# A change to a kernel

A Trainium2 kernel in raw Bass. Each change is traced through the code before it is run; then its result is given, and at the end why.

## The inputs

From the reference program:

~~~python
kernel_name = 'mk_conv_attn_hybrid_d2_conv_nchw128_r2_04ec46'
~~~

The reference program's inputs, by name, type and shape:

~~~text
x: float32 [8, 64, 32, 32]
L0_conv_offset_w: float32 [18, 64, 3, 3]
L0_conv_offset_b: float32 [18]
L0_conv_weight: float32 [64, 64, 3, 3]
L0_conv_bias: float32 [64]
L1_attn_w_q: float32 [1024, 64]
L1_attn_w_k: float32 [1024, 64]
L1_attn_w_v: float32 [1024, 64]
L1_attn_w_o: float32 [64, 1024]
L1_ffn_sigma: float32 [16]
L1_ffn_phi: float32 [2048, 16]
L1_ffn_M_u: float32 [4, 3, 64, 64]
L1_ffn_M_phi_plus: float32 [4, 16, 64, 64]
L1_ffn_M_phi_minus: float32 [4, 16, 64, 64]
L1_ffn_log_weights: float32 [4]
L1_ffn_gumbel: float32 [4]
~~~

## The kernel

This version passes the check below. Parts that the changes do not touch are left out, as marked.

~~~python
# ... lines 1 to 10 stand in the diff
AX = mybir.AxisListType
P = 128
B, C, H, W = 8, 64, 32, 32
S = H * W
G = B // 2
NT = S // P
K2 = 9
HP = H + 2
PIX = HP * HP
NCH = -(-PIX // P)
FRONT = HP + 1
HEADS, E = 16, 64
NPAIR = HEADS // 2
KF = 16
NSC = 4
# ... lines 26 to 31 stand in the diff
    def __call__(self, ins):
        self.n += 1
        ins.then_inc(self.sem, 1)
        self.eng.wait_ge(self.sem, self.base + self.n)
def wait_apart(eng, sem, value, apart):
    eng.wait_ge(sem, value)
    eng.sem_inc(apart, 1)
def open_memory(nc, ctx, stage):
    def sb(name, shape, dt=F32):
        return ctx.enter_context(nc.sbuf_tensor(f"{stage}_{name}", shape, dt))
    def ps(name, shape, dt=F32):
        return ctx.enter_context(nc.psum_tensor(f"{stage}_{name}", shape, dt))
    def sem(name):
        return ctx.enter_context(nc.semaphore(f"{stage}_{name}"))
    return sb, ps, sem
def offsets_stage(nc, m, d):
    with ExitStack() as ctx:
        sb, ps, sem = open_memory(nc, ctx, "offsets")
        pair_avg = sb("pair_avg", [P, P])
        offw = sb("offw", [P, K2, 36])
        offb = sb("offb", [36, 1])
        base = sb("base", [P, NT, 2, 18])
        rowbase = sb("rowbase", [P, 4 * NT * 2 * K2])
# ... lines 55 to 64 left out
        at = sb("at", [P, NT, 2, K2, 2])
# ... lines 66 to 76 left out
        s_const = sem("const")
        s_w = sem("w")
        s_zero = sem("zero")
        s_dve = sem("dve")
        s_apart = sem("apart")
# ... lines 82 to 86 left out
        s_conv = sem("conv")
# ... lines 88 to 97 left out
            def _(dve):
                dve.memset(xpad[:, :, :], 0.0).then_inc(s_zero, 1)
                dve.memset(offw[:, :, :], 0.0).then_inc(s_zero, 1)
                dve.memset(zrow[:, :], 0.0).then_inc(s_zero, 1)
                dve.sem_inc(s_pixps, 3)
                dve.sem_inc(s_loop, 1)
                dve.sem_inc(s_offread, 1)
                dve.sem_inc(s_offS, 1)
                dve.sem_inc(s_pixT, 3)
# ... lines 107 to 256 left out
def deform_stage(nc, m, d):
    with ExitStack() as ctx:
        sb, ps, sem = open_memory(nc, ctx, "deform")
        convw = sb("convw", [P, 5, C])
# ... lines 261 to 268 left out
        s_w = sem("w")
# ... lines 270 to 273 left out
        s_dve = sem("dve")
        s_apart = sem("apart")
# ... lines 276 to 283 left out
            def _(dve):
                dve.memset(smpT[:, :, 4, :], 1.0).then_inc(s_ones, 1)
                dve.sem_inc(s_gfree[0], 1)
                dve.sem_inc(s_gfree[1], 1)
                dve.sem_inc(s_smpT, 2)
                dve.sem_inc(s_evac, 2)
                dve.sem_inc(s_res, 2)
                dve.sem_inc(s_out, 2)
        with nc.Block() as block:
            @block.sync
            def _(sp):
                sp.dma_start(convw[:, 0:4, :], d.convw[0:512].rearrange("(k p) o -> p k o", p=P)).then_inc(s_w, 16)
                sp.dma_start(convw[0:64, 4, :], d.convw[512:576]).then_inc(s_w, 16)
                sp.dma_start(convw[64:65, 4, :], d.convb).then_inc(s_w, 16)
                sp.wait_ge(s_w, 48)
# ... lines 299 to 330 left out
            def _(pe):
                pe.wait_ge(s_w, 48)
                with pe.Fori(0, G * NT) as it:
                    for r in range(2):
# ... lines 335 to 343 left out
                        pe.wait_ge(s_xs, it + 1)
# ... lines 345 to 351 left out
            def _(act):
                with act.Fori(0, G) as g:
                    with act.Fori(0, NT) as t:
                        it = g * NT + t
                        act.wait_ge(s_res, 2 * it + 2)
                        act.activation(xs[:, :], m.X[:, g, bass.ds(t * P, P)], ACT.Copy).then_inc(s_xs, 1)
                        for r in range(2):
# ... lines 359 to 362 left out
                            act.activation(smpT[0:C, r, 4, :], psT[0:C, r, 1, 0:P], ACT.Copy).then_inc(s_evac, 1)
                        for r in range(2):
                            n = it * 2 + r
                            act.wait_ge(s_res, n + 3)
                            act.activation(m.T[:, g * 2 + (r + 1), t, :], psR[:, r, 0:C], ACT.Copy).then_inc(s_out, 1)
def norm_stage(nc, m, d):
    with ExitStack() as ctx:
        sb, ps, sem = open_memory(nc, ctx, "norm")
        stats = sb("stats", [P, NT, 6])
        mv = sb("mv", [P, NT, 2])
        var = sb("var", [P, NT])
# ... lines 374 to 380 stand in the diff
        s_zero = sem("zero")
        s_var = sem("var")
        s_std = sem("std")
# ... lines 384 to 394 stand in the diff
                    for t in range(NT):
                        ins = dve.bn_stats(stats[:, t, :], m.T[:, b + 1, t, :])
                    step(ins)
                    dve.sem_inc(s_apart, 1)
                    for t in range(NT):
                        ins = dve.bn_aggr(mv[:, t, :], stats[:, t, :])
                    step(ins)
                    step(dve.tensor_scalar(var[:, :], mv[:, :, 1], LN_EPS, None, ALU.add))
                    dve.sem_inc(s_var, 1)
                    dve.wait_ge(s_std, b + 1)
                    step(dve.reciprocal(rstd[:, :], std[:, :]))
                    for t in range(NT):
# ... lines 407 to 420 stand in the diff
                with pe.Fori(0, B) as b:
                    wait_apart(pe, s_xn, b + 1, s_apart)
                    for t in range(NT):
                        ins = pe.transpose(psX[0:C, t // 4, (t % 4) * P:(t % 4) * P + P], xn[:, t, :], m.ident[:, :])
                    ins.then_inc(s_xnT, 1)
# ... lines 426 to 701 stand in the diff
        sb, ps, sem = open_memory(nc, ctx, "spectral")
        mix = sb("mix", [P, KF, NSC, 2, P])
        mixu = sb("mixu", [P, NSC, 3, P])
        s_w = sem("w")
        s_zero = sem("zero")
        s_dve = sem("dve")
        s_apart = sem("apart")
        s_sq = sem("sq")
        s_ex = sem("ex")
        with ExitStack() as pre:
# ... lines 712 to 714 left out
            mu = sbp("mu", [P, NSC, 3, C])
            part = sbp("part", [P, KF, C])
# ... lines 717 to 729 left out
            with nc.Block() as block:
                @block.sync
                def _(sp):
                    for h in range(2):
                        rows = slice(C * h, C * h + C)
                        sp.dma_start(mp[rows].rearrange("p i k e -> p (i k) e"), d.mpp.rearrange("i k d e -> d (i k) e")).then_inc(s_w, 16)
                        sp.dma_start(mm[rows].rearrange("p i k e -> p (i k) e"), d.mpm.rearrange("i k d e -> d (i k) e")).then_inc(s_w, 16)
                        sp.dma_start(mu[rows].rearrange("p i k e -> p (i k) e"), d.mu.rearrange("i k d e -> d (i k) e")).then_inc(s_w, 16)
# ... lines 738 to 742 left out
                def _(pool):
                    pool.memset(mix[:, :, :, :, :], 0.0).then_inc(s_zero, 1)
                    pool.memset(mixu[:, :, :, :], 0.0).then_inc(s_zero, 1)
                @block.scalar
                def _(act):
                    act.wait_ge(s_w, 16 * 9)
                    act.activation(sig4[:, :], sig[:, :], ACT.Sqrt).then_inc(s_sq, 1)
                    act.wait_ge(s_sq, 1)
                    act.activation(sig[:, :], sig4[:, :], ACT.Sqrt).then_inc(s_sq, 1)
                    act.wait_ge(s_ex, 1)
                    act.activation(soft[:, :], lw[:, :], ACT.Exp).then_inc(s_sq, 1)
# ... lines 754 to 798 left out
        perm = sb("perm", [P, 2, 2, P])
# ... lines 800 to 807 left out
        up = sb("up", [P, 2, 4, P])
# ... lines 809 to 814 left out
        s_perm = sem("perm")
# ... lines 816 to 823 left out
        s_up = sem("up")
        s_tz = [sem("tz0"), sem("tz1")]
        s_full = sem("full")
# ... lines 827 to 833 left out
            def _(sp):
                sp.dma_start(perm[:, :, :, :], d.perm).then_inc(s_perm, 16)
                sp.wait_ge(s_perm, 16)
            @block.vector
            def _(dve):
                dve.memset(uT[:, 0:2], 0.0).then_inc(s_zero, 1)
                dve.sem_inc(s_full, 8)
                dve.sem_inc(s_ea, 2)
                dve.sem_inc(s_ed, 2)
                dve.sem_inc(s_mix, 2)
                dve.sem_inc(s_fin, 2)
        with nc.Block() as block:
# ... lines 846 to 860 left out
            def _(pool):
                with pool.Fori(0, G) as g:
                    pool.wait_ge(s_mix, KF * g + 2)
                    for b in range(2):
                        ins = pool.tensor_copy(traw[:, :, b, :], m.T[:, 2 * g + (1 + b), :, :])
                    ins.then_inc(s_traw, 1)
# ... lines 867 to 930 left out
            def _(act):
                with act.Fori(0, G) as g:
# ... lines 933 to 935 left out
                    act.activation(uT[:, 2:2 + S], psU[:, :, :].rearrange("p a n -> p (a n)"), ACT.Copy).then_inc(s_uT, 1)
                    act.wait_ge(s_upps, g + 1)
                    act.activation(up[:, :, :, :].rearrange("p a b n -> p (a b n)"),
                                   psU[:, :, :].rearrange("p a n -> p (a n)"), ACT.Copy).then_inc(s_up, 1)
                    copies(act, g, 0, s_ea)
                    act.wait_ge(s_mix, KF * g + KF + 2)
                    act.activation(fin[:, :, 0], acc[:, 0, :], ACT.Copy).then_inc(s_fin, 1)
            @block.vector
            def _(dve):
                N = 4
                with dve.Fori(0, G) as g:
# ... lines 947 to 951 left out
                    dve.sem_inc(s_apart, 1)
# ... lines 953 to 957 left out
                    dve.sem_inc(s_var, 1)
                    dve.wait_ge(s_std, g + 1)
                    step(dve.reciprocal(rstd[:, :, :], std[:, :, :]))
                    for t in range(NT):
                        for b in range(2):
                            ins = dve.tensor_scalar(un[:, t, b, :], m.T[:, 2 * g + (1 + b), t, :], mv[:, t, b, 0:1],
                                                    rstd[:, t, b:b + 1], ALU.subtract, ALU.mult)
                    ins.then_inc(s_un, 1)
                    copies(dve, g, 1, s_ed)
# ... lines 967 to 977 stand in the diff
        m.T = sb("T", [P, B + 1, NT, C])
        with ExitStack() as conv:
            sbc, _, _ = open_memory(nc, conv, "conv")
            m.X = sbc("X", [P, G, S])
            m.Wc = sbc("Wc", [P, G, NT, 2, K2, 4])
# ... lines 983 to 990 stand in the diff
    p = np.arange(P)
    n = np.arange(NT)[None, :] * P + p[:, None]
    tap = np.arange(K2)
    base = np.zeros((P, NT, 2, K2, 2), f)
    base[..., 0] = (n // W - 1)[:, :, None, None] + (tap // 3)[None, None, None, :]
    base[..., 1] = (n % W - 1)[:, :, None, None] + (tap % 3)[None, None, None, :]
    image = 2 * np.arange(G)[:, None, None, None] + np.arange(2)[None, None, :, None]
    rowbase = np.broadcast_to((FRONT + image * PIX + HP + 1).astype(f), (G, NT, 2, K2)).reshape(1, -1)
    angle = np.power(10000.0, 2.0 * np.arange(E // 2) / E).astype(f)
    theta = (np.arange(S, dtype=f)[:, None] * angle[None, :]).astype(np.float64)
    cos = np.cos(theta).astype(f).T
    sin = np.sin(theta).astype(f).T
    feat = np.arange(P) % E
    sign = np.where(feat % 2 == 0, -1, 1).astype(f)[:, None]
    perm = np.zeros((P, 2, 2, P), f)
    for par in range(2):
        tok = 2 * np.arange(P) + par
        perm[tok % P, par, tok // P, P - 1 - np.arange(P)] = 1
    masks = np.zeros((P, 2, P), f)
    masks[:, 0] = np.where(p[None, :] > p[:, None], MASKED, 0)
    masks[:, 1] = np.where(p[:, None] > p[None, :], MASKED, 0)
    return dict(
        pair_avg=np.where(p[:, None] // 2 == p[None, :] // 2, 0.5, 0).astype(f),
        base=base.reshape(P, NT, 2, 18), rowbase=np.repeat(rowbase, P, 0), ident=np.eye(P, dtype=f),
        cos=np.ascontiguousarray(cos[feat // 2]), sin=np.ascontiguousarray(sign * sin[feat // 2]), perm=perm, masks=masks)
def layouts(i):
    t = np.ascontiguousarray
    def heads(w):
        return w.T.reshape(C, NPAIR, P)
    def swapped(w):
        return w.reshape(-1, 2, C)[:, ::-1].reshape(-1, C)
    wq, wk, wv = i["L1_attn_w_q"], i["L1_attn_w_k"], i["L1_attn_w_v"]
    phi = i["L1_ffn_phi"][:S].reshape(HB, 2, KF).transpose(2, 1, 0)
    return dict(
        x=i["x"],
        offw=t(i["L0_conv_offset_w"].reshape(18, C, K2).transpose(1, 2, 0)),
# ... lines 1027 to 1033 stand in the diff
        phi=t(np.pad(phi, ((0, 0), (0, 0), (P, 0)))))
def kernel(**inputs):
    import concourse.bacc as bacc
    from concourse.bass_utils import run_bass_kernel_spmd
    arrays = layouts({k: np.asarray(v) for k, v in inputs.items()})
# ... lines 1039 to 1045 left out
~~~

## The check

Each version is built for the chip and then run in the instruction-level simulator with its race detector on. The run must end, and the outputs must be finite and agree with the reference within bounds. A version can fail by a data race, a semaphore race, a deadlock, NaN or inf, wrong values, a read of memory that it has not written, or a refusal by the build. The simulator fills memory that was never written with NaN and refuses most reads of bytes that still belong to an earlier tile.

## Change 1, to the kernel above

~~~diff
--- before.py
+++ after.py
@@ -1,10 +1,10 @@
 from contextlib import ExitStack
-from types import SimpleNamespace
 import numpy as np
 import concourse.bass as bass
 from concourse import mybir
 F32 = mybir.dt.float32
 BF16 = mybir.dt.bfloat16
+F32R = mybir.dt.float32r
 I32 = mybir.dt.int32
 ALU = mybir.AluOpType
 ACT = mybir.ActivationFunctionType
@@ -26,6 +26,8 @@
 HB = 512
 MASKED = -1.0e30
 GN_EPS, LN_EPS = 1e-5, 1e-5
+class Names:
+    pass
 class Chain:
     def __init__(self, eng, sem, base=0):
         self.eng, self.sem, self.base, self.n = eng, sem, base, 0
@@ -374,7 +376,7 @@
         std = sb("std", [P, NT])
         rstd = sb("rstd", [P, NT])
         xn = sb("xn", [P, NT, C])
-        xT = sb("xT", [C, S])
+        xT = sb("xT", [P, S], F32R)
         psX = ps("psX", [P, 2, HB])
         s_dve = sem("dve")
         s_apart = sem("apart")
@@ -384,11 +386,21 @@
         s_xn = sem("xn")
         s_xnT = sem("xnT")
         s_xT = sem("xT")
+        s_xh = sem("xh")
+        s_w = sem("w")
+        s_wh = sem("wh")
+        s_wst = sem("wst")
+        wf = sb("wf", [P, NPAIR, 5 * P])
+        ws = sb("ws", [P, 2, NPAIR, 5 * P], F32R)
         s_st = sem("st")
         with nc.Block() as block:
             @block.vector
             def _(dve):
                 dve.memset(m.T[:, 0, :, :], 0.0).then_inc(s_zero, 1)
+                dve.wait_ge(s_w, 32)
+                dve.tensor_copy(ws[:, 0, :, :], wf[:, :, :]).then_inc(s_wh, 1)
+                dve.wait_ge(s_wh, 1)
+                dve.tensor_tensor(ws[:, 1, :, :], wf[:, :, :], ws[:, 0, :, :].bitcast(F32), ALU.subtract).then_inc(s_wh, 1)
                 N = 4
                 with dve.Fori(0, B) as b:
                     step = Chain(dve, s_dve, b * N)
@@ -407,14 +419,17 @@
                         ins = dve.tensor_scalar(xn[:, t, :], m.T[:, b + 1, t, :], mv[:, t, 0:1], rstd[:, t:t + 1],
                                                 ALU.subtract, ALU.mult)
                     ins.then_inc(s_xn, 1)
-                    dve.wait_ge(s_xnT, b + 1)
+                    dve.wait_ge(s_xh, b + 1)
+                    dve.tensor_tensor(xT[C:P, :].rearrange("p (a n) -> p a n", a=2), psX[0:C, :, :],
+                                      xT[0:C, :].bitcast(F32).rearrange("p (a n) -> p a n", a=2),
+                                      ALU.subtract).then_inc(s_xT, 1)
             @block.scalar
             def _(act):
                 with act.Fori(0, B) as b:
                     act.wait_ge(s_var, b + 1)
                     act.activation(std[:, :], var[:, :], ACT.Sqrt).then_inc(s_std, 1)
                     act.wait_ge(s_xnT, b + 1)
-                    act.activation(xT[:, :].rearrange("p (a n) -> p a n", a=2), psX[0:C, :, :], ACT.Copy).then_inc(s_xT, 1)
+                    act.activation(xT[0:C, :].rearrange("p (a n) -> p a n", a=2), psX[0:C, :, :], ACT.Copy).then_inc(s_xh, 1)
                     act.wait_ge(s_st, 32 * b + 32)
             @block.tensor
             def _(pe):
@@ -426,276 +441,375 @@
                     pe.wait_ge(s_xT, b + 1)
             @block.sync
             def _(sp):
+                for h in range(2):
+                    sp.dma_start(wf[C * h:C * h + C], d.w5.rearrange("g p n -> p g n")).then_inc(s_w, 16)
+                sp.wait_ge(s_wh, 2)
+                for h in range(2):
+                    sp.dma_start(d.wsplit[:, :, h, :].rearrange("g p n -> p g n"), ws[:, h, :, :].bitcast(F32)).then_inc(s_wst, 16)
+                sp.wait_ge(s_wst, 32)
                 with sp.Fori(0, B) as b:
                     sp.wait_ge(s_xT, b + 1)
-                    sp.dma_start(d.xn[b], xT[:, :]).then_inc(s_st, 16)
-                    sp.dma_start(d.xn[b + 1], xT[:, :]).then_inc(s_st, 16)
+                    sp.dma_start(d.xn[b], xT[:, :].bitcast(F32)).then_inc(s_st, 16)
+                    sp.dma_start(d.xn[b + 1], xT[:, :].bitcast(F32)).then_inc(s_st, 16)
                 sp.wait_ge(s_st, 32 * B)
 UNITS = {
-    0: [[("max", 7), ("max", 6)], [("max", 5), ("max", 4), ("yT",)], [("max", 3), ("max", 2), ("max", 1), ("out",)],
-        [("max", 0), ("row",), ("rope", 0, 0)], [("rope", 0, 1)], [("rope", 1, 0)], [("rope", 1, 1)], [("v",)]],
-    1: [[("max", 7)], [("max", 6)], [("max", 5)], [("max", 4)], [("max", 3), ("max", 2)], [("max", 1), ("max", 0)],
-        [("row",)], []],
+    0: [[("max", 7), ("max", 6)], [("max", 5), ("max", 4)], [("max", 3), ("max", 2), ("max", 1)],
+        [("out",), ("max", 0), ("rope", 0)], [("row",), ("rope", 1)], [("rope", 2)], [("rope", 3)], [("v", 0), ("v", 1)]],
+    1: [[("max", 7)], [("max", 6)], [("max", 5)], [("max", 4), ("out",)], [("max", 3), ("max", 2)],
+        [("max", 1), ("max", 0)], [("row",)], []],
 }
-FIRST = [("rope", 0, 0), ("rope", 0, 1), ("rope", 1, 0), ("rope", 1, 1), ("v",)] + [("max", i) for i in range(7, -1, -1)] + [("row",)]
 BODY_HEADS = 4
-ORDER = [(h, j, u) for h in range(BODY_HEADS) for j in range(NT) for u in UNITS[h % 2][j]]
-NU = len(ORDER)
-V_AT = {h: ORDER.index((h, NT - 1, ("v",))) for h in (0, 2)}
-ROW_AT = [[i for i, (hh, _, u) in enumerate(ORDER) if u == ("row",)][h - 1] - (NU if h == 0 else 0) for h in range(BODY_HEADS)]
+SLOTS = 3
+ORDER = [(h, j, u) for h in range(BODY_HEADS) for j in range(NT) for u in [("S", j)] + UNITS[h % 2][j]]
+AHEAD = [(2, 7, ("rope", r)) for r in range(4)] + [(2, 7, ("v", 0)), (2, 7, ("v", 1))] + \
+        [(3, 7, ("max", i)) for i in range(NT - 1, -1, -1)] + [(3, 7, ("row",))]
+N_BODY, N_AHEAD = len(ORDER), len(AHEAD)
+assert N_BODY % SLOTS == 0
+BY_ACT = ("S", "row")
+def reads_before(units, n, by_act):
+    return sum((u[0] in BY_ACT) == by_act for _, _, u in units[:n])
+ACT_AHEAD, DVE_AHEAD = reads_before(AHEAD, N_AHEAD, True), reads_before(AHEAD, N_AHEAD, False)
+ACT_BODY, DVE_BODY = reads_before(ORDER, N_BODY, True), reads_before(ORDER, N_BODY, False)
+def spread(width):
+    lead = HB - width // 2 if width > HB else 0
+    return lead, [(0, width // 2), (width // 2, width)] if width > HB else [(0, width)]
+def places(kind):
+    return [i for i, (_, _, u) in enumerate(ORDER) if u[0] == kind]
 def attention_stage(nc, m, d):
     NIT = B * HEADS // BODY_HEADS
     CB = HEADS // BODY_HEADS
     poff = [sum(S - P * i for i in range(j)) for j in range(NT)]
+    ptot = poff[-1] + P
     with ExitStack() as ctx:
         sb, ps, sem = open_memory(nc, ctx, "attention")
-        xb = sb("xb", [C, 2, S])
-        w5 = sb("w5", [C, 2, 5, P])
-        wo = sb("wo", [P, NPAIR, C])
+        xb = sb("xb", [P, 2, S], F32R)
+        wt = sb("wt", [P, 2, 2, 5, P], F32R)
+        wo = sb("wo", [E + 1, HEADS, E + 1])
         cosT = sb("cosT", [P, S])
         sinT = sb("sinT", [P, S])
-        qT = sb("qT", [E + 1, 4, S])
-        kT = sb("kT", [E + 1, 4, S])
-        qb = sb("qb", [E, 4, S], BF16)
-        kb = sb("kb", [E, 4, S], BF16)
+        Qh = sb("Qh", [P, 4, S], F32R)
+        Ql = sb("Ql", [P, 4, S], F32R)
+        Kh = sb("Kh", [P, 4, S], F32R)
+        Kl = sb("Kl", [P, 4, S], F32R)
         tA = sb("tA", [P, 2, HB])
         tB = sb("tB", [P, 2, HB])
-        probs = sb("probs", [P, poff[-1] + P])
-        V = sb("V", [P, 2, NT, 2, E + 1])
-        Y = sb("Y", [P, 2, NT, P])
-        YT = sb("YT", [P, NT * P])
+        qk = sb("qk", [P, 2, HB])
+        probs = sb("probs", [P, 2, S])
+        probs_h = sb("probs_h", [P, ptot], F32R)
+        probs_l = sb("probs_l", [P, ptot], F32R)
+        Vh = sb("Vh", [P, 2, NT, 2, E + 1], F32R)
+        Vl = sb("Vl", [P, 2, NT, 2, E], F32R)
+        yT = sb("yT", [E + 1, 2, S])
+        scaled = sb("scaled", [P, NT, C])
         mx = sb("mx", [P, 2, NT])
         rec = sb("rec", [P, NT])
         identb = sb("identb", [P, P], BF16)
         mask_f = sb("mask_f", [P, 2, P])
         mask_b = sb("mask_b", [P, 2, P], BF16)
-        psS = ps("psS", [P, 2, S])
-        psM = ps("psM", [P, S])
-        psY = ps("psY", [P, 2, 4, P])
+        pss = ps("pss", [P, SLOTS, S])
+        psY = ps("psY", [P, S])
         s_const = sem("const")
         s_init = sem("init")
+        s_zero = sem("zero")
         s_apart = sem("apart")
         s_in = [sem("in0"), sem("in1")]
         s_full = sem("full")
-        s_free = sem("free")
-        s_sfull = sem("sfull")
-        s_exp = sem("exp")
+        s_act = sem("act")
+        s_dve = sem("dve")
+        s_hi = sem("hi")
         s_pv = sem("pv")
-        s_pa = sem("pa")
-        s_da = sem("da")
-        s_cast = sem("cast")
+        s_lo = sem("lo")
+        s_sum = sem("sum")
+        s_H = sem("H")
+        s_L = sem("L")
+        s_low = sem("low")
         s_rec = sem("rec")
         s_y = sem("y")
         with nc.Block() as block:
             @block.sync
             def _(sp):
-                sp.dma_start(wo[:, :, :], d.wo).then_inc(s_const, 16)
+                sp.wait_ge(s_init, 4)
+                for h in range(2):
+                    sp.dma_start(wo[0:E, h::2, 0:E], d.wo[E * h:E * h + E]).then_inc(s_const, 16)
                 sp.dma_start(cosT[:, :], d.cos).then_inc(s_const, 16)
                 sp.dma_start(sinT[:, :], d.sin).then_inc(s_const, 16)
                 sp.dma_start(mask_f[:, :, :], d.masks).then_inc(s_const, 16)
-                sp.wait_ge(s_const, 64)
+                sp.wait_ge(s_const, 80)
             @block.gpsimd
             def _(pool):
-                pool.memset(V[:, :, :, :, E:E + 1], 1.0).then_inc(s_init, 1)
-                pool.memset(Y[:, :, :, :], 0.0).then_inc(s_init, 1)
+                pool.memset(yT[:, 1, :], 1.0).then_inc(s_init, 1)
+                pool.memset(Vh[:, :, :, :, E:E + 1].bitcast(F32), 1.0).then_inc(s_init, 1)
+                pool.memset(wo[:, :, :], 0.0).then_inc(s_init, 1)
+                pool.wait_ge(s_init, 3)
+                pool.memset(wo[E:E + 1, :, E:E + 1], 1.0).then_inc(s_init, 1)
             @block.vector
             def _(dve):
-                dve.memset(kT[E:E + 1, :, :], 1.0).then_inc(s_init, 1)
-                dve.tensor_copy(identb[:, :], m.ident[:, :]).then_inc(s_init, 1)
-                dve.wait_ge(s_const, 64)
-                dve.tensor_copy(mask_b[:, :, :], mask_f[:, :, :]).then_inc(s_init, 1)
-                dve.sem_inc(s_free, 1)
-                dve.sem_inc(s_exp, 2)
+                for n, t in enumerate((Qh, Ql, Kh, Kl)):
+                    dve.memset(t[E:P, 0:4:2, :].bitcast(F32), 0.0)
+                    dve.memset(t[0:E, 1:4:2, :].bitcast(F32), 0.0).then_inc(s_zero, 1)
+                dve.wait_ge(s_zero, 4)
+                dve.memset(Kl[E:E + 1, 0:4:2, :].bitcast(F32), 1.0)
+                dve.memset(Kl[0:1, 1:4:2, :].bitcast(F32), 1.0).then_inc(s_zero, 1)
+                dve.tensor_copy(identb[:, :], m.ident[:, :]).then_inc(s_zero, 1)
+                dve.wait_ge(s_const, 80)
+                dve.tensor_copy(mask_b[:, :, :], mask_f[:, :, :]).then_inc(s_zero, 1)
+                dve.sem_inc(s_lo, 2)
                 dve.sem_inc(s_pv, NT)
-                dve.sem_inc(s_pa, 2)
+                dve.sem_inc(s_sum, 2)
+                dve.sem_inc(s_H, 2)
                 dve.sem_inc(s_y, 1)
-        N0 = len(FIRST)
         with nc.Block() as block:
             @block.sync
             def _(sp):
                 def load(r, image, pair):
-                    sp.dma_start(xb[:, r, :], d.xn[image]).then_inc(s_in[r], 16)
-                    sp.dma_start(w5[:, r, :, :], d.w5[pair]).then_inc(s_in[r], 16)
+                    sp.dma_start(xb[:, r, :].bitcast(F32), d.xn[image]).then_inc(s_in[r], 16)
+                    sp.dma_start(wt[:, r, :, :, :].rearrange("p s a n -> p (s a n)").bitcast(F32),
+                                 d.wsplit[pair].rearrange("p s n -> p (s n)")).then_inc(s_in[r], 16)
+                v1, v0 = [i for i, (_, _, u) in enumerate(ORDER) if u == ("v", 1)]
                 load(0, 0, 0)
                 with sp.Fori(0, B) as b:
                     with sp.Fori(0, CB) as c:
                         it = b * CB + c
-                        sp.wait_ge(s_full, it * NU + max(1, N0 - NU + V_AT[0] + 1))
+                        sp.wait_ge(s_full, it * N_BODY + max(1, N_AHEAD - N_BODY + v1 + 1))
                         load(1, b, 2 * c + 1)
-                        sp.wait_ge(s_full, it * NU + max(FIRST.index(("v",)) + 1, N0 - NU + V_AT[2] + 1))
+                        sp.wait_ge(s_full, it * N_BODY + max(6, N_AHEAD - N_BODY + v0 + 1))
                         load(0, b + (c + 1) // CB, ((c + 1) % CB) * 2)
                 sp.wait_ge(s_in[0], 32 * NIT + 32)
                 sp.wait_ge(s_in[1], 32 * NIT)
             @block.tensor
             def _(pe):
-                def unit(u, n, it, h, pair_out):
-                    pe.wait_ge(s_free, n + 1)
+                def unit(h, u, slot, it, head=None):
                     kind = u[0]
+                    out = pss[:, slot, :]
                     nh = (h + 1) % BODY_HEADS
                     pp = 1 - h // 2
-                    if kind == "max":
+                    if kind == "S":
+                        j = u[1]
+                        if j == 0:
+                            pe.wait_ge(s_L, 4 * (2 * it + h // 2) + 4)
+                            pe.wait_ge(s_act, it * ACT_BODY + (ACT_AHEAD + ROW_READ[h]))
+                        lead, pieces = spread(S - P * j)
+                        for a, (kt, qt) in enumerate(((Kh, Qh), (Kl, Qh), (Kh, Ql))):
+                            for c0, c1 in pieces:
+                                pe.matmul(out[:, lead + c0:lead + c1], kt[:, h, P * j:P * j + P],
+                                          qt[:, h, P * j + c0:P * j + c1], start=(a == 0), stop=(a == 2 and c0 != 0))
+                        ins = pe.matmul(out[:, lead:lead + P], identb[:, :], mask_b[:, 1, :], start=False, stop=True)
+                    elif kind == "max":
                         i = u[1]
                         if i == NT - 1:
-                            pe.wait_ge(s_cast, 4 * (2 * it + (h + 1) // 2) + 4)
-                        for c0 in range(0, (i + 1) * P, HB):
-                            c1 = min(c0 + HB, (i + 1) * P)
-                            pe.matmul(psM[:, c0:c1], qb[:, nh, i * P:(i + 1) * P], kb[:, nh, c0:c1], start=True,
-                                      stop=(c1 < (i + 1) * P))
-                        ins = pe.matmul(psM[:, i * P:(i + 1) * P], identb[:, :], mask_b[:, 0, :], start=False, stop=True)
+                            pe.wait_ge(s_H, 4 * (2 * it + (h + 1) // 2) + 6)
+                        width = (i + 1) * P
+                        lead, pieces = spread(width)
+                        for c0, c1 in pieces:
+                            pe.matmul(out[:, lead + c0:lead + c1], Qh[:, nh, i * P:(i + 1) * P], Kh[:, nh, c0:c1],
+                                      start=True, stop=(c1 < width))
+                        ins = pe.matmul(out[:, lead + width - P:lead + width], identb[:, :], mask_b[:, 0, :],
+                                        start=False, stop=True)
                     elif kind == "row":
+                        pe.wait_ge(s_dve, it * DVE_BODY + (DVE_AHEAD + MAX_READ[h]))
                         for i in range(NT):
-                            ins = pe.transpose(psM[0:1, i * P:(i + 1) * P], mx[:, nh % 2, i:i + 1], m.ident[:, :])
+                            ins = pe.transpose(out[0:1, i * P:(i + 1) * P], mx[:, nh % 2, i:i + 1], m.ident[:, :])
                     elif kind == "rope":
-                        w, c = u[1:]
-                        if w == 0 and c == 0:
+                        w, c = divmod(u[1], 2)
+                        if u[1] == 0:
                             pe.wait_ge(s_in[pp], 32 * (it + 1 + h // 2))
                         for a in range(2):
-                            ins = pe.matmul(psM[:, a * HB:(a + 1) * HB], w5[:, pp, 2 * w + a, :],
-                                            xb[:, pp, c * HB:(c + 1) * HB], start=True, stop=True)
+                            for part in range(2):
+                                ins = pe.matmul(out[:, a * HB:(a + 1) * HB], wt[:, pp, part, 2 * w + a, :],
+                                                xb[:, pp, c * HB:(c + 1) * HB], start=(part == 0), stop=(part == 1))
                     elif kind == "v":
-                        for t in range(NT):
-                            ins = pe.matmul(psM[:, t * P:(t + 1) * P], xb[:, pp, t * P:(t + 1) * P], w5[:, pp, 4, :],
-                                            start=True, stop=True)
-                    elif kind == "yT":
+                        for t in range(4):
+                            tok = (4 * u[1] + t) * P
+                            for part in range(2):
+                                ins = pe.matmul(out[:, t * P:(t + 1) * P], xb[:, pp, tok:tok + P], wt[:, pp, part, 4, :],
+                                                start=(part == 0), stop=(part == 1))
+                    elif kind == "out":
+                        project(out, (h - 1) % 2, BODY_HEADS * it + h + 1, head)
+                        return
+                    ins.then_inc(s_full, 1)
+                def project(out, buffer, count, head):
+                    pe.wait_ge(s_y, count)
+                    for t in range(NT):
+                        ins = pe.matmul(out[:, t * P:t * P + E + 1], yT[:, buffer, t * P:(t + 1) * P], wo[:, head, :],
+                                        start=True, stop=True)
+                    ins.then_inc(s_full, 1)
+                def pv(it, h, j):
+                    pe.wait_ge(s_lo, 32 * it + 8 * h + j + 3)
+                    if j == 0:
                         pe.wait_ge(s_y, BODY_HEADS * it + h + 1)
-                        for t in range(NT):
-                            ins = pe.transpose(psM[:, t * P:(t + 1) * P], Y[:, pp, t, :], m.ident[:, :])
-                    elif kind == "out":
-                        for t in range(NT):
-                            ins = pe.matmul(psM[:, t * C:(t + 1) * C], YT[:, t * P:(t + 1) * P], wo[:, pair_out, :],
-                                            start=True, stop=True)
-                    ins.then_inc(s_full, 1)
-                for n, u in enumerate(FIRST):
-                    h = 2 if u[0] in ("rope", "v") else 3
-                    unit(u, n, -1, h, 0)
+                    q = poff[j] - P * j
+                    for a, (v, cols, pr) in enumerate(((Vh, E + 1, probs_h), (Vl, E, probs_h), (Vh, E + 1, probs_l))):
+                        for c0, c1 in ((P * j, HB), (max(P * j, HB), S)):
+                            if c0 < c1:
+                                ins = pe.matmul(psY[0:cols, c0:c1], v[:, h // 2, j, h % 2, :], pr[:, q + c0:q + c1],
+                                                start=(a == 0 and j == 0), stop=(a == 2 and P * j + P == c1),
+                                                skip_group_check=True)
+                    ins.then_inc(s_pv, 1)
+                for n, (h, _, u) in enumerate(AHEAD):
+                    if n >= SLOTS:
+                        by_act = AHEAD[n - SLOTS][2][0] in BY_ACT
+                        pe.wait_ge(s_act if by_act else s_dve, reads_before(AHEAD, n - SLOTS, by_act) + 1)
+                    unit(h, u, n % SLOTS, -1)
                 with pe.Fori(0, B) as b:
                     with pe.Fori(0, CB) as c:
                         it = b * CB + c
-                        n = 0
-                        for h in range(BODY_HEADS):
-                            def pv(j):
-                                pe.wait_ge(s_exp, 32 * it + 8 * h + j + 3)
-                                if j == 0:
-                                    pe.wait_ge(s_y, BODY_HEADS * it + h + 1)
-                                for i in range(j, NT):
-                                    q = poff[j] + (i - j) * P
-                                    ins = pe.matmul(psY[:, i // 4, i % 4, 0:E + 1], probs[:, q:q + P],
-                                                    V[:, h // 2, j, h % 2, :], start=(j == 0 and i % 4 == 0),
-                                                    stop=(i == j), skip_group_check=True)
-                                ins.then_inc(s_pv, 1)
-                            for j in range(NT):
-                                pe.wait_ge(s_exp, 32 * it + 8 * h + j + 1)
-                                if j == 0:
-                                    pe.wait_ge(s_free, it * NU + (N0 + ROW_AT[h] + 2))
-                                for c0 in range(P * j, S, HB):
-                                    c1 = min(c0 + HB, S)
-                                    pe.matmul(psS[:, j % 2, c0 - P * j:c1 - P * j], kT[:, h, P * j:P * j + P],
-                                              qT[:, h, c0:c1], start=True, stop=(c0 != P * j))
-                                pe.matmul(psS[:, j % 2, 0:P], identb[:, :], mask_b[:, 1, :], start=False,
-                                          stop=True).then_inc(s_sfull, 1)
-                                for u in UNITS[h % 2][j]:
-                                    unit(u, it * NU + (N0 + n), it, h, (2 * c + NPAIR - 1) % NPAIR if h == 0 else 2 * c)
-                                    n += 1
-                                if j > 0:
-                                    pv(j - 1)
-                            pv(NT - 1)
-                nn = N0 + NU * NIT
-                unit(("yT",), nn, NIT, 0, 0)
-                unit(("out",), nn + 1, NIT, 0, NPAIR - 1)
+                        for n, (h, j, u) in enumerate(ORDER):
+                            if u[0] == "S" and j == 1 and h > 0:
+                                pv(it, h - 1, NT - 1)
+                            if n >= SLOTS:
+                                by_act = ORDER[n - SLOTS][2][0] in BY_ACT
+                                count = reads_before(ORDER, n - SLOTS, by_act) + 1
+                                pe.wait_ge(s_act if by_act else s_dve,
+                                           it * (ACT_BODY if by_act else DVE_BODY) + ((ACT_AHEAD if by_act else DVE_AHEAD) + count))
+                            elif n == 0:
+                                pe.wait_ge(s_act, it * ACT_BODY + ACT_AHEAD)
+                                pe.wait_ge(s_dve, it * DVE_BODY + DVE_AHEAD)
+                            unit(h, u, (N_AHEAD + n) % SLOTS, it, (BODY_HEADS * c + HEADS - 1) % HEADS if h == 0 else BODY_HEADS * c + (h - 1))
+                            if n + 1 == N_BODY or ORDER[n + 1][2][0] == "S":
+                                if j >= 2:
+                                    pv(it, h, j - 2)
+                                elif j == 0 and h > 0:
+                                    pv(it, h - 1, NT - 2)
+                        pv(it, BODY_HEADS - 1, NT - 2)
+                        pv(it, BODY_HEADS - 1, NT - 1)
+                pe.wait_ge(s_act, NIT * ACT_BODY + ACT_AHEAD)
+                pe.wait_ge(s_dve, NIT * DVE_BODY + DVE_AHEAD)
+                project(pss[:, 0, :], 1, BODY_HEADS * NIT + 1, HEADS - 1)
             @block.scalar
             def _(act):
-                def unit(u, n, h):
+                def leave(it, h):
+                    act.wait_ge(s_pv, 32 * it + 8 * h + 2 * NT)
+                    act.activation(yT[:, h % 2, :], psY[0:E + 1, :], ACT.Copy).then_inc(s_y, 1)
+                def unit(h, u, slot, n, it):
                     nh = (h + 1) % BODY_HEADS
                     pp = 1 - h // 2
+                    if u[0] == "S":
+                        j = u[1]
+                        width = S - P * j
+                        lead, _ = spread(width)
+                        act.wait_ge(s_full, n + 1)
+                        act.wait_ge(s_lo, 32 * it + 8 * h + j + 1)
+                        act.activation(probs[:, j % 2, 0:width], pss[:, slot, lead:lead + width], ACT.Exp,
+                                       scale=float(E) ** -0.5)
+                        act.wait_ge(s_pv, 32 * it + 8 * h + j + 1)
+                        act.activation(probs_h[:, poff[j]:poff[j] + width], pss[:, slot, lead:lead + width], ACT.Exp,
+                                       scale=float(E) ** -0.5).then_inc(s_act, 1)
                     if u[0] == "row":
+                        row = 0 if nh % 2 else E
                         act.wait_ge(s_full, n + 1)
-                        act.activation(qT[E:E + 1, nh, :], psM[0:1, :], ACT.Copy, scale=-1.0).then_inc(s_free, 1)
+                        act.activation(Qh[row:row + 1, nh, :], pss[0:1, slot, :], ACT.Copy, scale=-1.0).then_inc(s_act, 1)
                     if u[0] == "v":
                         act.wait_ge(s_full, n + 1)
-                        act.activation(V[:, pp, :, :, 0:E],
-                                       psM[:, :].rearrange("p (t a e) -> p t a e", t=NT, a=2), ACT.Copy).then_inc(s_free, 1)
-                    if u[0] == "yT":
-                        act.wait_ge(s_full, n + 1)
-                        act.activation(YT[:, :], psM[:, :], ACT.Copy).then_inc(s_free, 1)
-                for n, u in enumerate(FIRST):
-                    unit(u, n, 2 if u[0] in ("rope", "v") else 3)
+                        act.activation(Vh[:, pp, 4 * u[1]:4 * u[1] + 4, :, 0:E],
+                                       pss[:, slot, 0:HB].rearrange("p (t a e) -> p t a e", t=4, a=2),
+                                       ACT.Copy).then_inc(s_hi, 1)
+                def upper(r, R, pp):
+                    w, c = divmod(r, 2)
+                    dst, cols = (Qh, Kh)[w], slice(c * HB, (c + 1) * HB)
+                    act.wait_ge(s_sum, R + r + 3)
+                    act.activation(dst[0:E, 2 * pp, cols], qk[0:E, r % 2, :], ACT.Copy)
+                    act.activation(dst[E:P, 2 * pp + 1, cols], qk[E:P, r % 2, :], ACT.Copy).then_inc(s_H, 1)
+                for n, (h, _, u) in enumerate(AHEAD):
+                    if n in (4, 5):
+                        for r in (2 * (n - 4), 2 * (n - 4) + 1):
+                            upper(r, 0, 0)
+                    unit(h, u, n % SLOTS, n, -1)
                 with act.Fori(0, NIT) as it:
-                    n = 0
-                    for h in range(BODY_HEADS):
-                        for j in range(NT):
-                            act.wait_ge(s_sfull, 32 * it + 8 * h + j + 1)
-                            act.wait_ge(s_pv, 32 * it + 8 * h + j + 1)
-                            act.activation(probs[:, poff[j]:poff[j] + S - P * j], psS[:, j % 2, 0:S - P * j], ACT.Exp,
-                                           scale=float(E) ** -0.5).then_inc(s_exp, 1)
-                            for u in UNITS[h % 2][j]:
-                                unit(u, it * NU + (N0 + n), h)
-                                n += 1
-                unit(("yT",), N0 + NU * NIT, 0)
+                    due = None
+                    for n, (h, j, u) in enumerate(ORDER):
+                        unit(h, u, (N_AHEAD + n) % SLOTS, it * N_BODY + (N_AHEAD + n), it)
+                        if u[0] == "S" and j == 1 and h > 0:
+                            leave(it, h - 1)
+                        if u[0] == "rope":
+                            due = (j + 1, u[1])
+                        if due and due[0] == j and (ORDER[n + 1][2][0] in ("S", "v")):
+                            upper(due[1], 8 * it + (4 if h == 0 else 8), 1 - h // 2)
+                            due = None
+                        if u[0] == "rope":
+                            due = (j + 1, u[1])
+                    leave(it, BODY_HEADS - 1)
             @block.vector
             def _(dve):
-                def unit(u, n, R, h, slot):
+                def add_out(slot, image, before):
+                    out = pss[:, slot, :].rearrange("p (t c) -> p t c", t=NT)
+                    dve.reciprocal(rec[:, :], out[:, :, E]).then_inc(s_rec, 1)
+                    dve.wait_ge(s_rec, 2 * before + 1)
+                    dve.tensor_tensor(scaled[:, :, :], out[:, :, 0:E], rec[:, :].unsqueeze(2).to_broadcast([P, NT, E]),
+                                      ALU.mult).then_inc(s_rec, 1)
+                    dve.wait_ge(s_rec, 2 * before + 2)
+                    dve.sem_inc(s_dve, 1)
+                    t = m.T[:, image, :, :].rearrange("p t c -> p (t c)")
+                    dve.tensor_tensor(t, t, scaled[:, :, :].rearrange("p t c -> p (t c)"), ALU.add)
+                def unit(h, u, slot, n, R, hi, image=None, before=None):
                     nh = (h + 1) % BODY_HEADS
                     pp = 1 - h // 2
+                    if u[0] not in BY_ACT:
+                        dve.wait_ge(s_full, n + 1)
                     if u[0] == "max":
                         i = u[1]
-                        dve.wait_ge(s_full, n + 1)
-                        dve.tensor_reduce(mx[:, nh % 2, i:i + 1], psM[:, 0:(i + 1) * P], AX.X, ALU.max).then_inc(s_free, 1)
+                        lead, _ = spread((i + 1) * P)
+                        dve.tensor_reduce(mx[:, nh % 2, i:i + 1], pss[:, slot, lead:lead + (i + 1) * P], AX.X,
+                                          ALU.max).then_inc(s_dve, 1)
                     if u[0] == "rope":
-                        w, c = u[1:]
-                        r = 2 * w + c
-                        dst = (qT, kT)[w]
-                        dve.wait_ge(s_full, n + 1)
-                        dve.wait_ge(s_pa, R + r + 1)
-                        dve.tensor_tensor(tA[:, r % 2, :], psM[:, 0:HB], cosT[:, c * HB:(c + 1) * HB], ALU.mult)
-                        dve.tensor_tensor(tB[:, r % 2, :], psM[:, HB:2 * HB], sinT[:, c * HB:(c + 1) * HB],
-                                          ALU.mult).then_inc(s_free, 1)
-                        dve.wait_ge(s_free, n + 2)
-                        dve.tensor_tensor(dst[0:E, 2 * pp + 1, c * HB:(c + 1) * HB], tA[E:P, r % 2, :], tB[E:P, r % 2, :],
-                                          ALU.add).then_inc(s_da, 1)
+                        r = u[1]
+                        cols = slice((r % 2) * HB, (r % 2 + 1) * HB)
+                        dve.wait_ge(s_sum, R + r + 1)
+                        dve.tensor_tensor(tA[:, r % 2, :], pss[:, slot, 0:HB], cosT[:, cols], ALU.mult)
+                        dve.tensor_tensor(tB[:, r % 2, :], pss[:, slot, HB:2 * HB], sinT[:, cols],
+                                          ALU.mult).then_inc(s_dve, 1)
+                    if u[0] == "v":
+                        tiles = slice(4 * u[1], 4 * u[1] + 4)
+                        dve.wait_ge(s_hi, hi)
+                        dve.tensor_tensor(Vl[:, pp, tiles, :, :],
+                                          pss[:, slot, 0:HB].rearrange("p (t a e) -> p t a e", t=4, a=2),
+                                          Vh[:, pp, tiles, :, 0:E].bitcast(F32), ALU.subtract).then_inc(s_dve, 1)
                     if u[0] == "out":
-                        dve.wait_ge(s_full, n + 1)
-                        t = m.T[:, slot, :, :].rearrange("p t c -> p (t c)")
-                        dve.tensor_tensor(t, t, psM[:, 0:NT * C], ALU.add).then_inc(s_free, 1)
-                for n, u in enumerate(FIRST):
-                    unit(u, n, 0, 2 if u[0] in ("rope", "v") else 3, 0)
+                        add_out(slot, image, before)
+                for n, (h, _, u) in enumerate(AHEAD):
+                    unit(h, u, n % SLOTS, n, 0, u[1] + 1 if u[0] == "v" else 0)
                 with dve.Fori(0, B) as b:
                     with dve.Fori(0, CB) as c:
                         it = b * CB + c
-                        n = 0
-                        for h in range(BODY_HEADS):
-                            for j in range(NT):
-                                for u in UNITS[h % 2][j]:
-                                    unit(u, it * NU + (N0 + n), 8 * it + (4 if h < 2 else 8), h,
-                                         b + (c + CB - 1) // CB if h == 0 else b + 1)
-                                    n += 1
-                            dve.wait_ge(s_pv, 32 * it + 8 * h + 2 * NT)
-                            dve.reciprocal(rec[:, :].rearrange("p (a t) -> p a t", a=2), psY[:, :, :, E]).then_inc(s_rec, 1)
-                            dve.wait_ge(s_rec, BODY_HEADS * it + h + 1)
-                            for a in range(2):
-                                ins = dve.tensor_tensor(
-                                    Y[:, h // 2, 4 * a:4 * a + 4, E * (h % 2):E * (h % 2) + E], psY[:, a, :, 0:E],
-                                    rec[:, 4 * a:4 * a + 4].unsqueeze(2).to_broadcast([P, 4, E]), ALU.mult)
-                            ins.then_inc(s_y, 1)
-                unit(("out",), N0 + NU * NIT + 1, 0, 0, B)
+                        for n, (h, j, u) in enumerate(ORDER):
+                            parts = sum(v[0] in ("v",) for _, _, v in ORDER[:n]) + 1
+                            unit(h, u, (N_AHEAD + n) % SLOTS, it * N_BODY + (N_AHEAD + n), 8 * it + (4 if h < 2 else 8),
+                                 4 * it + (2 + parts), b + (c + CB - 1) // CB if h == 0 else b + 1,
+                                 BODY_HEADS * it + h)
+                            if n + 1 == N_BODY or ORDER[n + 1][2][0] == "S":
+                                at = reads_before(ORDER, ORDER.index((h, j, ("S", j))), True) + 1
+                                dve.wait_ge(s_act, it * ACT_BODY + (ACT_AHEAD + at))
+                                cols = slice(poff[j], poff[j] + S - P * j)
+                                dve.tensor_tensor(probs_l[:, cols], probs[:, j % 2, 0:S - P * j],
+                                                  probs_h[:, cols].bitcast(F32), ALU.subtract).then_inc(s_lo, 1)
+                dve.wait_ge(s_full, N_AHEAD + N_BODY * NIT + 1)
+                add_out(0, B, BODY_HEADS * NIT)
             @block.gpsimd
             def _(pool):
-                def add(r, n, R, pp):
-                    w, c = r // 2, r % 2
-                    dst, low = (qT, kT)[w], (qb, kb)[w]
-                    cols = slice(c * HB, (c + 1) * HB)
-                    pool.wait_ge(s_free, n + 2)
-                    pool.tensor_tensor(dst[0:E, 2 * pp, cols], tA[0:E, r % 2, :], tB[0:E, r % 2, :], ALU.add).then_inc(s_pa, 1)
-                    pool.wait_ge(s_pa, R + r + 3)
-                    wait_apart(pool, s_da, R + r + 1, s_apart)
-                    pool.tensor_copy(low[:, 2 * pp:2 * pp + 2, cols], dst[0:E, 2 * pp:2 * pp + 2, cols]).then_inc(s_cast, 1)
+                def add_and_lower(r, read, R, pp):
+                    w, c = divmod(r, 2)
+                    up, lo, cols = (Qh, Kh)[w], (Ql, Kl)[w], slice(c * HB, (c + 1) * HB)
+                    pool.wait_ge(s_dve, read)
+                    pool.wait_ge(s_H, R + r + 1)
+                    pool.tensor_tensor(qk[:, r % 2, :], tA[:, r % 2, :], tB[:, r % 2, :], ALU.add).then_inc(s_sum, 1)
+                    pool.wait_ge(s_H, R + r + 3)
+                    for n, rows in enumerate((slice(0, E), slice(E, P))):
+                        slot = 2 * pp + n
+                        pool.tensor_tensor(lo[rows, slot, cols], qk[rows, r % 2, :], up[rows, slot, cols].bitcast(F32),
+                                           ALU.subtract).then_inc(s_low, 1)
+                        pool.wait_ge(s_low, 2 * R + 2 * r + n + 1)
+                    pool.sem_inc(s_L, 1)
                 for r in range(4):
-                    add(r, r, 0, 0)
-                ropes = [i for i, (_, _, u) in enumerate(ORDER) if u[0] == "rope"]
+                    add_and_lower(r, r + 1, 0, 0)
+                ropes = places("rope")
                 with pool.Fori(0, NIT) as it:
-                    for r in range(4):
-                        add(r, it * NU + (N0 + ropes[r]), 8 * it + 4, 1)
-                    for r in range(4):
-                        add(r, it * NU + (N0 + ropes[4 + r]), 8 * it + 8, 0)
+                    for k, n in enumerate(ropes):
+                        add_and_lower(k % 4, it * DVE_BODY + (DVE_AHEAD + reads_before(ORDER, n, False) + 1),
+                                      8 * it + (4 if k < 4 else 8), 1 - k // 4)
+def after(h, kind, by_act, back=0):
+    n = [i for i, (hh, _, u) in enumerate(ORDER) if hh == h % BODY_HEADS and u[0] == kind][-1]
+    return reads_before(ORDER, n + 1, by_act) - ((ACT_BODY if by_act else DVE_BODY) if h < 0 else 0)
+ROW_READ = [after(h - 1, "row", True) for h in range(BODY_HEADS)]
+MAX_READ = [after(h, "max", False) for h in range(BODY_HEADS)]
 SEGMENTS = [(0, 64, 3), (64, 128, 2), (128, 256, 1), (256, 512, 0)]
 def spectral_stage(nc, m, d):
     with ExitStack() as ctx:
@@ -967,11 +1081,27 @@
                     dve.wait_ge(s_mix, KF * g + KF + 2)
                     dve.tensor_copy(fin[:, :, 1], acc[:, 1, :]).then_inc(s_fin, 1)
                     dve.wait_ge(s_out, 16 * g + 16)
+STOP = None
+TDUMP = None
+def dump(nc, m):
+    with nc.semaphore("dbg") as q, nc.Block() as block:
+        @block.sync
+        def _(sp):
+            sp.dma_start(TDUMP[:, 512:], m.T[:, 1:, :, :].rearrange("p a b c -> p (a b c)")).then_inc(q, 16)
+            sp.wait_ge(q, 16)
 def program(nc, a, out):
-    d = SimpleNamespace(out=out, **a)
+    d = Names()
+    d.out = out
+    d.x, d.offw, d.offb, d.convw = a["x"], a["offw"], a["offb"], a["convw"]
+    d.convb, d.w5, d.wo, d.sigma = a["convb"], a["w5"], a["wo"], a["sigma"]
+    d.logw, d.gumbel, d.mu, d.mpp = a["logw"], a["gumbel"], a["mu"], a["mpp"]
+    d.mpm, d.phi, d.pair_avg, d.base = a["mpm"], a["phi"], a["pair_avg"], a["base"]
+    d.rowbase, d.ident, d.cos, d.sin = a["rowbase"], a["ident"], a["cos"], a["sin"]
+    d.perm, d.masks = a["perm"], a["masks"]
     d.table = nc.dram_tensor("table", (FRONT + B * PIX, 4, C), F32).ap()
-    d.xn = nc.dram_tensor("xn", (B + 1, C, S), F32).ap()
-    m = SimpleNamespace()
+    d.xn = nc.dram_tensor("xn", (B + 1, P, S), F32).ap()
+    d.wsplit = nc.dram_tensor("wsplit", (NPAIR, P, 2, 5 * P), F32).ap()
+    m = Names()
     with ExitStack() as ctx:
         sb, ps, sem = open_memory(nc, ctx, "kept")
         m.ident = sb("ident", [P, P])
@@ -983,8 +1113,12 @@
             m.IDX = sbc("IDX", [P, G * NT, 2, K2], I32)
             offsets_stage(nc, m, d)
             deform_stage(nc, m, d)
+        if STOP == 'conv':
+            return dump(nc, m)
         norm_stage(nc, m, d)
         attention_stage(nc, m, d)
+        if STOP == 'attn':
+            return dump(nc, m)
         spectral_stage(nc, m, d)
 def constants():
     f = np.float32
@@ -1027,7 +1161,7 @@
         offb=i["L0_conv_offset_b"].reshape(18, 1),
         convw=t(i["L0_conv_weight"].reshape(C, C, K2).transpose(2, 1, 0).reshape(K2 * C, C)),
         convb=i["L0_conv_bias"].reshape(1, C),
-        w5=t(np.stack([heads(wq), heads(swapped(wq)), heads(wk), heads(swapped(wk)), heads(wv)], 0).transpose(2, 1, 0, 3)),
+        w5=t(np.stack([heads(wq), heads(swapped(wq)), heads(wk), heads(swapped(wk)), heads(wv)], 0).transpose(2, 1, 0, 3).reshape(NPAIR, C, 5 * P)),
         wo=t(i["L1_attn_w_o"].T.reshape(NPAIR, P, C).transpose(1, 0, 2)),
         sigma=i["L1_ffn_sigma"], logw=i["L1_ffn_log_weights"], gumbel=i["L1_ffn_gumbel"],
         mu=i["L1_ffn_M_u"], mpp=i["L1_ffn_M_phi_plus"], mpm=i["L1_ffn_M_phi_minus"],
~~~

### Trace

1. Hunks in order.
- Imports and names: `SimpleNamespace` gives way to `Names`; `F32R` is added.
- Norm: `xT` becomes `[P, S]` F32R with a high half (ACT) and a low half (DVE). New are `wf`, `ws`, `s_xh`, `s_w`, `s_wh`, `s_wst`, and DMAs to `d.wsplit`.
- Tables: `UNITS`, `ORDER`, `AHEAD` and the read counters are new.
- Attention: Q/K/V/probs are split into high and low buffers. PSUM is `pss` (3 slots) plus `psY`. The semaphores `s_act`, `s_dve`, `s_hi`, `s_lo`, `s_sum`, `s_H`, `s_L`, `s_low` are new, and all engine loops are rewritten.
- Program: `d` fields are listed, `d.xn` is widened, `STOP` is None. Layout: `w5` is reshaped.

2. Norm: does the low half race with the high half? ACT writes `xT[0:C]` after `s_xnT` and raises `s_xh`; DVE waits `s_xh, b + 1`, reads `psX` and `xT[0:C]`, writes `xT[C:P]`, and raises `s_xT`. For b+1, ACT has already passed `s_st, 32 * b + 32`, so both stores have left `xT`. The removed DVE wait on `s_xnT` protected `xn`; `s_xh` follows `s_xnT` on ACT, so that protection survives. The DVE op has one PSUM input, which the Trainium skill's PSUM page permits.

3. Norm weights: `s_w` reaches 32 before `ws[:,0]` is copied, `s_wh` 1 before the subtraction, and 2 before the store, which `s_wst` 32 completes. `d.wsplit` is written before attention loads it.

4. Space. PSUM: `pss` is 3 × 4 KiB = 6 banks and `psY` 2 banks, exactly 8. SBUF per partition in attention: kept 18944; `xb` 8192; `wt` 10240; `wo` 4160; cos and sin 8192; Q/K 65536; tA, tB, qk 12288; probs 8192; high and low probs 2 × 4608 × 4 = 36864; V 16512; `yT` 8192; the rest about 3936. The total is near 201248 bytes, against roughly 212992. It fits with over 11 KiB left.

5. PSUM spans: is one matmul ever across a bank? `spread(896)` gives lead 64 and pieces 0..448 and 448..896, landing at 64..512 and 512..960. `spread(640)` gives lead 192, landing at 192..512 and 512..832. Each piece ends or starts at 512, so no piece crosses. The diagonal mask (128 wide) fits within its piece.

6. Initial bytes: are unused halves of Q/K defined? The vector memsets zero rows E:P of even slots and 0:E of odd slots in all four tensors. After `s_zero` 4, ones go to row 64 (even) or row 0 (odd) of `Kl`, where the negated maximum of `Qh` is multiplied. `wo` is zeroed before its corner of ones and before the DMA (`s_init` 4). `yT[:,1]` is ones, for the dummy first `out`, whose result goes to image slot 0.

7. The AHEAD part, R = 0. Starts are `s_sum` 2 and `s_H` 2.
- DVE rope 0 waits `s_sum` 1 and rope 1 waits 2; both pass.
- Pool r=0 waits `s_H` 1, adds, and makes `s_sum` 3. Then it waits `s_H` 3.
- ACT at n == 4 runs `upper(0)` (waits `s_sum` 3, makes `s_H` 3) and `upper(1)`. At n == 5 it runs `upper(2)` and `upper(3)`.

Four calls are made, so `s_sum` ends at 6, `s_H` at 6 and `s_L` at 4. The `max` unit's wait of `s_H` 6 and the first `S` wait of `s_L` 4 are both met.

8. Probability ring, k = 32·it + 8·h + j. ACT waits `s_lo` k+1 (starts at 2), so the DVE subtraction k−2 is done before `probs[:, j % 2]` is reused. It waits `s_pv` k+1 (starts at 8), so pv k−8 is done before `probs_h` is rewritten. `pv` waits `s_lo` k+3, meaning subtraction k is done. `leave(h-1)` waits `s_pv` 32·it+8·h+8, the full previous head. These agree.

9. Does the body call `upper` for each rope, as AHEAD did? The ACT loop is: `unit(...)`; then `if u[0] == "rope": due = (j + 1, u[1])`; then `if due and due[0] == j and (ORDER[n + 1][2][0] in ("S", "v")): upper(...)`; then the rope assignment again. Run for h = 0, it = 0:
- j=3, rope 0: due = (4, 0); 4 ≠ 3, no call.
- j=4, S: due[0] matches, but the next unit is `row`; no call. `row`: the next unit is `rope`; no call. rope 1: the first assignment replaces due with (5, 1) before the test; 5 ≠ 4. `upper(0)` is lost.
- j=5, S: the next unit is `rope`; no call. rope 2 sets due = (6, 2). `upper(1)` is lost.
- j=6, S: the next unit is `rope`; rope 3 sets due = (7, 3). `upper(2)` is lost.
- j=7, S: the next unit is `v`, due[0] is 7, and `upper(3)` is called.

10. What do the others wait for? R = 4. Pool r=0 waits `s_H` 5 (it holds 6), adds into `qk[:, 0]`, and raises `s_sum` to 7. Then `pool.wait_ge(s_H, R + r + 3)` needs 7 while `s_H` stays 6. The only body increment of `s_H` is inside `upper`. ACT's sole call, `upper(3)`, waits `s_sum` R + 3 + 3 = 10, while `s_sum` is 7 and only Pool raises it. Pool waits for ACT and ACT waits for Pool.

11. Does another engine break the cycle? DVE rope 2 needs `s_sum` 7 and passes; rope 3 needs 8 and stops. DVE never increments `s_sum` or `s_H` in this block, and PE increments neither. PE then stops on slots or on `s_L`. The cycle arises on every schedule.

12. Can something be met sooner? The out path: `s_rec` waits 2·before+1 and 2·before+2 with before = 4·it+h, one `out` per head, so counts match. Its `sem_inc(s_dve, 1)` follows a wait on the last PSUM read. Input loads are ordered by `s_full`, and `s_in` advances by 32 per load. F32R legality in the builder is not fully covered by the Trainium skill; the printed writers use F32R outputs or bitcasts, and nothing shows a refusal.

13. Weighing: the doubled assignment drops three of four `upper` calls in the first body pass, and the resulting wait cycle between Pool and ACT is certain. A build refusal over F32R operands is only a residual possibility. The forecast is a hang in the first attention iteration, around j = 6 or 7 of head 0.

Verdict before the run: it deadlocks (chance of passing: 3 in 100).

### Result

The version deadlocked.

~~~text
DeadlockException: Deadlock detected!
simulate(): machine quiescent with 26 timeline(s) still parked — deadlock:
  core 0 I-1469: parked on SemWait { wait: SyncWait { sync_type: semaphore, id: 156, ant_name: Some("attention_dve"), wait_mode: sem_ge_reg, wait_value: None, wait_reg: Some("PE_tmp_1466") }, receive_overhead_ns: 29 }
  core 0 I-2317: parked on SemWait { wait: SyncWait { sync_type: semaphore, id: 160, ant_name: Some("attention_sum"), wait_mode: sem_ge_reg, wait_value: None, wait_reg: Some("Activation_tmp_2314") }, receive_overhead_ns: 8 }
[cut]
~~~

## Trying a fix

Steps 9 and 10 found it. The `attention_sum` entry, with `Activation_tmp_2314`, is ACT in `upper(3)` wanting 10; the `attention_dve` entry is PE waiting for a slot, as step 11 allows. The rest is cut. Only the assignment before the test overwrites the pending rope.

~~~diff
--- before.py
+++ after.py
@@ -721,6 +721,4 @@
                         if u[0] == "S" and j == 1 and h > 0:
                             leave(it, h - 1)
-                        if u[0] == "rope":
-                            due = (j + 1, u[1])
                         if due and due[0] == j and (ORDER[n + 1][2][0] in ("S", "v")):
                             upper(due[1], 8 * it + (4 if h == 0 else 8), 1 - h // 2)
~~~

With one assignment left, after the test, `upper(0)`, `upper(1)` and `upper(2)` run at ropes 1, 2 and 3, and `upper(3)` after `S` of j=7. Each body group then adds 4 to `s_H`, as the `max` waits expect, and each `upper` needs only earlier rope reads. No space changes. The remaining risk is a race or wrong value in the body, which the hang hid; the ring counts recounted from the code agree. Chance of passing: 82 in 100.

The patched version passed the check.

The run passed, so the deadlock is gone and the body loop ends with right values and no race reported; the patched version was not run on a chip. The patch cures the fault: `upper` is now called for each of the four ropes of a group, and no wait is loosened. It gives up no overlap and no part of the change, and the check reported no other fault.

## Why change 1 failed

The rule comes from the code: every wait value needs enough increments, and two engines must not each wait for an increment that the other makes only later. Before the change no skipped call could starve this path, because Pool raised `s_pa` and DVE raised `s_da` themselves for every rope. A chip would hang too, since the Trainium skill's page on debugging hangs lists unsatisfiable semaphore waits as a cause of kernel hangs; not run.

The trace in hindsight. The forecast of a deadlock was right, by the right cause. Step 9 decided it by running `due` through j=3 to 7, and step 10 supplied the counts; both hold. Step 11 left PE open between slots and `s_L`; the message shows PE on `attention_dve`, a slot wait. The build produced a program that ran, so the F32R doubt of step 12 and the space sum of step 4 are settled for the build. The pass of the patched version supports the counts of steps 7 and 8 but settles nothing about a chip.

To carry over. When a software-pipelined loop carries a pending item in one variable, run it for consecutive items and check that the old item is consumed before the new one is stored. Then count the increments of the skipped action against every wait on them.
